# A change to a kernel

A Trainium2 kernel in raw Bass. Each change is traced through the code before it is run; then its result is given, and at the end why.

## The inputs

From the reference program:

~~~python
kernel_name = 'mk_xattn_seq_d2_seqx_r8_60ec42'
~~~

The reference program's inputs, by name, type and shape:

~~~text
x: float32 [8, 256, 256]
ctx_2048: float32 [8, 1601, 256]
mask_BxS2_bf1: bool [8, 1601]
L0_xattn_Wq: float32 [256, 256]
L0_xattn_Wk: float32 [256, 256]
L0_xattn_Wv: float32 [256, 256]
L0_xattn_Wo: float32 [256, 256]
L0_xattn_ln_gamma: float32 [256]
L0_xattn_ln_beta: float32 [256]
L0_xattn_gate: float32 [1]
L1_xattn_ln1_w: float32 [256]
L1_xattn_ln1_b: float32 [256]
L1_xattn_q_w: float32 [256, 256]
L1_xattn_q_b: float32 [256]
L1_xattn_k_w: float32 [256, 256]
L1_xattn_k_b: float32 [256]
L1_xattn_v_w: float32 [256, 256]
L1_xattn_v_b: float32 [256]
L1_xattn_cproj_w: float32 [256, 256]
L1_xattn_cproj_b: float32 [256]
L1_xattn_ln2_w: float32 [256]
L1_xattn_ln2_b: float32 [256]
L1_xattn_fc_w: float32 [256, 1024]
L1_xattn_fc_b: float32 [1024]
L1_xattn_proj_w: float32 [1024, 256]
L1_xattn_proj_b: float32 [256]
~~~

## The kernel

This version passes the check below. Parts that the changes do not touch are left out, as marked.

~~~python
from contextlib import ExitStack
import concourse.bass as bass
from concourse import mybir
F32 = mybir.dt.float32
BF16 = mybir.dt.bfloat16
ALU = mybir.AluOpType
ACT = mybir.ActivationFunctionType
AX = mybir.AxisListType
P = 128
B, T, S, D, H, DH, FF = 8, 256, 1601, 256, 16, 16, 1024
NT = -(-S // P)
LAST = S - (NT - 1) * P
FULL = (NT - 1) * P
CH = D // P
TT = T // P
HG = 4
NG = H // HG
VW = DH + 1
FT = FF // P
PARTS = ((0, 0), (0, 1), (1, 0), (1, 1), (0, 2), (2, 0))
RP = len(PARTS) * DH
RA = RP + 1
RB = RA + 3
CW = 401
CS = 400
LN_EPS = 1e-5
MASKED = -3.0e38
GELU_A, GELU_B = 0.7978845608028654, 0.044715
UNITS = NG * NT
LOOPS = 6
EARLY = 6
CHUNKS_AT = [[(1, 6)], [(1, 7)], [(1, 8)], [(1, 9), (1, 10)], [(1, 11)], [(1, 12), (1, 13)], [(1, 14)], [(1, 15)],
             [(2, 0)], [(2, 1)], [(2, 2)], [(2, 3)], [(2, 4), (2, 5)]]
MAXIMA_AT = {9: ("MX", 1), 22: ("MX", 2), 35: ("MX", 3), 48: ("MX", 4)}
VALUES_AT = {34: ("V", 0), 36: ("V", 1), 38: ("V", 2), 42: ("V", 3), 45: ("V", 4), 49: ("V", 5), 51: ("V", 6)}
# ... lines 36 to 47 left out
APPLY_AT = {0: 0, 4: 1, 6: 2, 7: 3, 8: 4, 10: 5, 11: 6}
STATS_AT = {31: 0, 32: 1, 34: 2, 36: 3, 37: 4, 42: 5, 43: 6}
CTX_LOAD_AT = (43, 22)
FETCHES = ((slice(0, 8), 2), (slice(8, 12), 3), (slice(12, 16), 4))
class Block:
    def __init__(self, n0, i, prep, prep_b, post, post_b):
        self.n0, self.i, self.par = n0, i, n0 % 2
        self.n = n0 + 2 * i
        self.prep, self.prep_b, self.post, self.post_b = prep, prep_b, post, post_b
        self.attends = 0 <= n0 < 16
        at = {}
# ... lines 59 to 66 left out
        self.at = {u: at[u] for u in sorted(at)}
        self.misc0 = 0
    def misc(self, piece):
        return self.misc0 + self.pieces.index(piece)
    def group(self, g):
        return 4 * self.n + g
    def split(self, o):
        return 9 * (self.n + 1) + o
    def split_ever(self, o):
        return self.n0 >= 0 or o >= 2
    def split_buffer(self, o):
        return (9 * (self.n0 + 1) + o) % 2
    def split_uses(self, o):
        return 9 * self.i + (9 * (self.n0 + 1) + o) // 2
    def uses_through(self, o, buf):
        s = 9 * (self.n0 + 1) + o
        last = s if s % 2 == buf else s - 1
        return 9 * self.i + last // 2 + 1
ORDER = {-1: (0, 0, None, 0), 0: (0, 1, None, 0), 1: (1, 0, 0, 0), 2: (0, 2, 0, 1), 3: (1, 1, 1, 0),
         14: (1, 7, 0, 7), 15: (None, 0, 1, 6), 16: (None, 0, 1, 7)}
def make_block(n0, i):
    prep, pb, post, qb = ORDER[n0]
    at_zero = {n: Block(n, 0, *ORDER[n]) for n in ORDER}
    count = {n: len(b.pieces) for n, b in at_zero.items()}
    blk = Block(n0, i, prep, pb + i, post, qb + i)
    per_loop = count[2] + count[3]
    if n0 <= 3:
        blk.misc0 = sum(count[n] for n in range(-1, n0)) + per_loop * i
    else:
        blk.misc0 = sum(count[n] for n in range(-1, 2)) + per_loop * LOOPS + sum(count[n] for n in range(14, n0))
    return blk
def walk(engine, visit):
    for n0 in (-1, 0, 1):
        visit(make_block(n0, 0))
    with engine.Fori(0, LOOPS) as i:
        for n0 in (2, 3):
            visit(make_block(n0, i))
    for n0 in (14, 15, 16):
        visit(make_block(n0, 0))
def split_no(piece):
    return 4 if piece[0] == "Q" else piece[2] + 5 * piece[1]
def chunk_cols(c):
    return 4 * P if c < 3 else LAST
def unit_chunks(blk, u):
    if not blk.attends:
        return []
    through = NG + 2 if blk.n0 < 15 else NG
    return [(u // NT + ahead, c) for ahead, c in CHUNKS_AT[u % NT] if u // NT + ahead < through]
FIRST_CHUNKS = [(NG, c) for c in range(16)] + [(NG + 1, c) for c in range(EARLY)]
def tile_pair(k):
    return range(2 * k, min(2 * k + 2, NT))
def tile_rows(j):
    return P if j < NT - 1 else LAST
def build(nc, x, ctx, mask, Wq0, Wk0, Wv0, Wo0, gamma0, beta0, gate, ln1_w, ln1_b, q_w, q_b, k_w, k_b, v_w, v_b,
          o_w, o_b, ln2_w, ln2_b, fc_w, fc_b, pj_w, pj_b, out):
    scr_k = nc.dram_tensor("scr_k", [CH, 3, P, S], BF16, kind="Internal").ap()
    scr_q = nc.dram_tensor("scr_q", [3, CH, P, T], BF16, kind="Internal").ap()
    scr_max = nc.dram_tensor("scr_max", [2, 3 * HG * TT, P], BF16, kind="Internal").ap()
    scr_mask = nc.dram_tensor("scr_mask", [B, S], BF16, kind="Internal").ap()
    scr_vb = nc.dram_tensor("scr_vb", [D], F32, kind="Internal").ap()
    scr_row = nc.dram_tensor("scr_row", [2, D], F32, kind="Internal").ap()
    es = ExitStack()
    with es:
        def sb(name, shape, dt=F32):
            return es.enter_context(nc.sbuf_tensor(name, shape, dt))
        def sem(name):
            return es.enter_context(nc.semaphore(name))
        wq = [sb(f"wq{l}", [P, CH, D]) for l in range(2)]
        wk = [sb(f"wk{l}", [P, CH, D]) for l in range(2)]
        wv = [sb(f"wv{l}", [P, CH, D]) for l in range(2)]
        wo = [sb(f"wo{l}", [P, NG, D]) for l in range(2)]
        wfc = sb("wfc", [P, CH, FF])
        wpj = sb("wpj", [P, FT, D])
        pj_bias = sb("pj_bias", [P, D])
        ident = sb("ident", [P, P])
        ident_h = sb("ident_h", [P, P], BF16)
        cols = sb("cols", [P, 41])
        c_g0, c_b0, c_w1, c_b1, c_w2, c_b2 = (cols[:, 2 * k:2 * k + 2] for k in range(6))
        kbias = [cols[:, 12:14], cols[:, 14:16]]
        qbias = [cols[:, 16:18], cols[:, 18:20]]
        ln_eps_col = cols[:, 38:39]
        tgate, neg_half = cols[:, 20:21], cols[:, 21:22]
        fcbias = cols[:, 22:30]
        vb_pad = [cols[:, 30:34], cols[:, 34:38]]
        bias_row = sb("bias_row", [1, 2, D])
        ctxn = sb("ctxn", [P, NT, D])
        ctxt = sb("ctxt", [P, NT, CH, P])
        vals = [sb(f"vals{k}", [P, NT, H, VW]) for k in range(2)]
        parts = [sb(f"parts{k}", [P, 3, 4 * P], BF16) for k in range(2)]
        rest = sb("rest", [P, 2, 4 * P])
# ... lines 157 to 162 left out
        max_rows = sb("max_rows", [3 * 8, P], BF16)
        o_raw = sb("o_raw", [P, T])
        o_den = sb("o_den", [P, T])
        o_t = sb("o_t", [P, NG, T])
        xin = [sb(f"xin{k}", [P, TT, D]) for k in range(2)]
        x1 = sb("x1", [P, TT, D])
# ... lines 169 to 172 left out
        z = sb("z", [P, 2, T])
        z2 = sb("z2", [P, 2, T])
        g_t = sb("g_t", [P, FT, T])
        y = sb("y", [P, TT, D])
        st = sb("st", [P, NT, 6])
        mv = sb("mv", [P, NT, 2])
        rstd = sb("rstd", [P, NT])
# ... lines 180 to 184 left out
        p_sc = es.enter_context(nc.psum_tensor("p_sc", [P, 2, 512], F32))
        p_mx = es.enter_context(nc.psum_tensor("p_mx", [P, 2, 2, 512], F32))
        p_acc = es.enter_context(nc.psum_tensor("p_acc", [P, 512], F32))
        p_misc = es.enter_context(nc.psum_tensor("p_misc", [P, 512], F32))
# ... lines 189 to 203 left out
        pool_step = sem("pool_step")
# ... lines 205 to 211 left out
        den_step = sem("den_step")
        o_ready = sem("o_ready")
# ... lines 214 to 229 left out
        ctx_eps = sem("ctx_eps")
        ctx_rstd = sem("ctx_rstd")
        ctx_normed = sem("ctx_normed")
        ln_stats = [sem(f"ln_stats{k}") for k in range(2)]
        ln_var = [sem(f"ln_var{k}") for k in range(2)]
        ln_eps = [sem(f"ln_eps{k}") for k in range(2)]
        ln_rstd = [sem(f"ln_rstd{k}") for k in range(2)]
        ln_done = [sem(f"ln_done{k}") for k in range(2)]
        kept = sem("kept")
        hid_biased = sem("hid_biased")
        square_ready = sem("square_ready")
        cube_ready = sem("cube_ready")
        tanh_ready = sem("tanh_ready")
        gelu_ready = sem("gelu_ready")
        y_out = sem("y_out")
        block = es.enter_context(nc.Block())
        raw = ctxt[:, :, :, :].rearrange("p a b c -> p (a b c)")
        raw_qkv = [raw[:, 512 * k:512 * k + 512].rearrange("p (c i) -> p c i", c=CH) for k in range(3)]
        raw_o = raw[:, 1536:2560].rearrange("p (c g q d) -> p c g q d", c=CH, g=NG, q=HG)
        N_RAW, N_LOAD = 3 + 2 * 16, 15 + 8 + 4
        LOADED, RAW_LOADED = 16 * N_LOAD, 16 * N_RAW
        def hold(engine, signal, value):
            if not isinstance(value, int):
                value = engine.to_reg(value)
            engine.wait_ge(const_made, 1)
            engine.wait_ge(signal, value)
        def attended_batch(blk):
            return {0: 0, 1: 1, 2: blk.i, 3: blk.i + 2, 14: 6, 15: 7}[blk.n0]
        def next_ctx(blk):
            if blk.n0 == 3:
                j = blk.i + 3
                return (j - j // B).with_bounds(min_val=2, max_val=B - 1)
            return {-1: 1, 0: 0, 1: 2, 2: blk.i + 1}[blk.n0]
        def next_prep_b(blk):
            return blk.i + (2 if blk.n0 == 1 else 3)
        def ctx_load(sp, blk_b, after_misc):
            if after_misc is not None:
                hold(sp, misc_ready, after_misc)
            sp.dma_start(ctxn[:, 0:NT - 1, :], ctx[blk_b, 0:FULL, :].rearrange("(p j) d -> p j d", j=NT - 1)
                         ).then_inc(ctx_in, 16)
            sp.dma_start(ctxn[0:LAST, NT - 1, :], ctx[blk_b, FULL:S, :]).then_inc(ctx_in, 16)
        @block.sync
        def _(sp):
# ... lines 273 to 291 left out
            with nc.allow_non_contiguous_dma(reason="a vector from columns, once"):
                sp.dma_start(scr_vb.rearrange("(c p) -> p c", p=P), cols[:, 39:41]).then_inc(vb_moved, 16)
                sp.wait_ge(vb_moved, 16)
                for q in range(HG):
# ... lines 296 to 337 left out
            def maxima_move(blk, g):
                G = blk.group(g)
                slot = g % 2
                hold(sp, misc_saved, blk.misc(("MX", g)) + 1)
                if blk.n0 > 0 or (blk.n0 == 0 and g >= 2):
                    hold(sp, max_in, 16 * (G - 1))
                sp.dma_start(scr_max[slot], max_rows[:, :]).then_inc(max_out, 16)
                hold(sp, max_out, 16 * (G + 1))
                heads = slice(HG * (g % NG), HG * (g % NG) + HG)
                sp.dma_start(qst[RA:RB, heads, :].rearrange("k h t -> k (h t)"),
                             scr_max[slot].rearrange("(k a) t -> k (a t)", k=3)).then_inc(max_in, 16)
            def visit(blk):
                n = blk.n
                if 0 <= blk.n0 < 16:
                    maker = Block(blk.n0 - 1, blk.i, None, 0, None, 0)
                    fetch_stacks(n, maker, 2, attended_batch(blk), blk.n0 == 0)
                if blk.n0 == 0:
                    sp.dma_start(xin[1][:, :, :], x[1].rearrange("(p t) d -> p t d", t=TT)).then_inc(x_in, 16)
                units = range(UNITS) if blk.attends else [u for u in blk.at]
                for u in units:
                    piece = blk.at.get(u)
                    kind = piece[0] if piece else None
                    if kind in ("K", "Q"):
                        split_out(blk, piece)
                    if piece == ("WO", 1) and blk.post == 0 and blk.prep == 0:
                        hold(sp, misc_saved, blk.misc(piece) + 1)
                        sp.dma_start(xin[1][:, :, :], x[blk.prep_b].rearrange("(p t) d -> p t d", t=TT)
                                     ).then_inc(x_in, 16)
                    if kind == "MX":
                        if blk.post == 1 and piece[1] == NG:
                            hold(sp, y_out, 16 * (blk.post_b + 1))
                        maxima_move(blk, piece[1])
                    if blk.n0 < 14 and (u == CTX_LOAD_AT[blk.par] if blk.attends else piece == ("T", NT // 2)):
                        ctx_load(sp, next_ctx(blk), blk.misc(("T", NT // 2)) + 1)
                    if piece == ("PJ", 1):
                        hold(sp, misc_saved, blk.misc(piece) + 1)
                        sp.dma_start(out[blk.post_b].rearrange("(p t) d -> p t d", t=TT), y[:, :, :]
                                     ).then_inc(y_out, 16)
                    if blk.prep is not None and (u == 26 if blk.attends else piece == ("Q",)):
                        fetch_stacks(n + 1, blk, 0, blk.prep_b, blk.n0 < 0)
                    if blk.prep is not None and (u == 40 if blk.attends else piece == ("K", 1, 3)):
                        fetch_stacks(n + 1, blk, 1, blk.prep_b, blk.n0 < 0)
            walk(sp, visit)
            sp.wait_ge(y_out, 16 * B)
        def kept_at(blk, prep):
            return xin[0] if blk.n0 == (14 if prep == 1 else 16) else x1_kept
        @block.gpsimd
        def _(pool):
            pool.memset(ident[:, :], 0.0).then_inc(pool_step, 1)
            pool.memset(ident_h[:, :], 0.0).then_inc(pool_step, 1)
            pool.wait_ge(pool_step, 2)
            for t in (ident, ident_h):
                pool.affine_select(out=t[:, :], in_=t[:, :], compare_op=ALU.not_equal, fill=1.0, base=0,
                                   pattern=[[-1, P]], channel_multiplier=1).then_inc(const_made, 1)
            pool.memset(raw[:, 1536:2560], 0.0).then_inc(const_made, 1)
            for l in range(2):
                pool.memset(wo[l][:, :, :], 0.0).then_inc(const_made, 1)
            pool.memset(ln_eps_col, LN_EPS).then_inc(pool_step, 1)
            pool.memset(neg_half, -0.5).then_inc(const_made, 1)
            pool.memset(vb_pad[0], 0.0).then_inc(const_made, 1)
            pool.memset(vb_pad[1], 0.0).then_inc(const_made, 1)
            for k in range(2):
                pool.memset(vals[k][:, :, :, DH], 1.0).then_inc(const_made, 1)
            pool.memset(ctxn[:, NT - 1, :], 0.0).then_inc(const_made, 1)
            pool.wait_ge(pool_step, 3)
            pool.wait_ge(const_made, 11)
            def split_low(blk, piece):
                o = split_no(piece)
                s, buf = blk.split(o), blk.split_buffer(o)
                w = chunk_cols(piece[2]) if piece[0] == "K" else 512
                pool.wait_ge(mid_ready, s + 1)
                pool.tensor_tensor(parts[buf][:, 2, 0:w], rest[:, buf, 0:w], parts[buf][:, 1, 0:w], ALU.subtract
                                   ).then_inc(low_ready, 1)
            def inverse_root(var, dst, b, var_sem, eps_sem, out_sem):
                pool.wait_ge(var_sem, b + 1)
                pool.tensor_tensor(dst, var, ln_eps_col.broadcast_to(list(dst.shape)), ALU.add).then_inc(eps_sem, 1)
                pool.wait_ge(eps_sem, b + 1)
                pool.tensor_tensor(dst, dst, neg_half.broadcast_to(list(dst.shape)), ALU.pow).then_inc(out_sem, 1)
            def visit(blk):
                units = range(UNITS) if blk.attends else [-1] + [u for u in blk.at]
                for u in units:
                    piece = blk.at.get(u)
                    if blk.prep == 0 and blk.n0 < 2 and u == (7 if blk.attends else -1):
                        inverse_root(mv[:, :, 1], rstd[:, :], blk.prep_b, ctx_var, ctx_eps, ctx_rstd)
                    if blk.n0 in (1, 3) and u == max(STATS_AT) + 2:
                        inverse_root(mv[:, :, 1], rstd[:, :], next_prep_b(blk), ctx_var, ctx_eps, ctx_rstd)
                    if blk.prep == 1 and u == 10:
                        inverse_root(mv2[:, :, 1], rstd2[:, :], blk.prep_b, ln_var[0], ln_eps[0], ln_rstd[0])
                    if blk.prep == 1 and u == 11:
                        pool.tensor_copy(kept_at(blk, blk.prep)[:, :, :], x1[:, :, :]).then_inc(kept, 1)
                    if blk.post == 1 and piece == ("WO", 1):
                        inverse_root(mv2[:, :, 1], rstd2[:, :], blk.post_b, ln_var[1], ln_eps[1], ln_rstd[1])
                        pool.wait_ge(ln_done[1], blk.post_b + 1)
                        pool.tensor_tensor(hid[:, :, :], hid[:, :, :],
                                           pj_bias[:, :].unsqueeze(1).broadcast_to([P, TT, D]), ALU.add
                                           ).then_inc(hid_biased, 1)
                    if piece and piece[0] in ("K", "Q"):
                        split_low(blk, piece)
            walk(pool, visit)
        def gelu_steps(blk, u, after):
            units = list(range(UNITS)) if blk.attends else list(blk.at)
            back = units.index(u) - ((1, 2, 3) if blk.attends else (0, 1, 1))[after]
            piece = blk.at.get(units[back]) if back >= 0 and blk.post == 1 else None
            return [piece[1]] if piece and piece[0] == "FC" else []
        @block.scalar
        def _(act):
            for w, src in ((wq[1], q_w), (wk[1], k_w), (wv[1], v_w)):
                act.dma_start(w[:, :, :], src.rearrange("(c i) o -> i c o", i=P)).then_inc(loaded, 16)
            act.dma_start(wfc[:, :, :], fc_w.rearrange("(c i) o -> i c o", i=P)).then_inc(loaded, 16)
            act.dma_start(wpj[:, :, :], pj_w.rearrange("(f i) o -> i f o", i=P)).then_inc(loaded, 16)
            act.dma_start(mask_u, mask).then_inc(loaded, 16)
            act.wait_ge(const_made, 8)
            with nc.allow_non_contiguous_dma(reason="a bias spread over the heads' rows, once"):
                for q in range(HG):
                    act.dma_start(wo[1][32 * q:32 * q + DH, :, :],
# ... lines 453 to 459 left out
            act.wait_ge(loaded, LOADED)
            act.activation(tgate, tgate, ACT.Tanh).then_inc(gate_ready, 1)
            def save_piece(blk, piece):
                kind, m = piece[0], blk.misc(piece)
# ... lines 464 to 473 left out
                elif kind == "K":
# ... lines 475 to 478 left out
                    act.activation(parts[buf][:, 0, 0:w], p_misc[:, 0:w], ACT.Identity,
                                   bias=kbias[blk.prep][:, piece[1]:piece[1] + 1]).then_inc(high_ready, 1)
                elif kind == "Q":
                    buf = blk.split_buffer(4)
                    act.wait_ge(parts_out[buf], 16 * blk.split_uses(4))
                    for c in range(CH):
                        ins = act.activation(parts[buf][:, 0, T * c:T * c + T], p_misc[:, T * c:T * c + T],
                                             ACT.Identity, bias=qbias[blk.prep][:, c:c + 1])
                    ins.then_inc(high_ready, 1)
                elif kind == "V":
                    k = piece[1]
                    dst = vals[1 - blk.par]
                    if k == 0 and blk.n0 >= 1:
                        act.wait_ge(weighed, UNITS * blk.n)
                    rows = tile_rows(2 * k)
                    js = slice(2 * k, min(2 * k + 2, NT))
                    nj = js.stop - js.start
                    act.activation(dst[0:rows, js, :, 0:DH],
                                   p_misc[0:rows, 0:D * nj].rearrange("p (j h d) -> p j h d", j=nj, h=H),
                                   ACT.Copy).then_inc(misc_saved, 1)
# ... lines 499 to 501 left out
                elif kind == "FC":
                    k, b = piece[1], blk.post_b
                    if k:
                        act.wait_ge(gelu_ready, 4 * b + k)
                    for a in range(2):
                        f = 2 * k + a
                        ins = act.activation(z[:, a, :], p_misc[:, T * a:T * a + T], ACT.Identity,
                                             bias=fcbias[:, f:f + 1])
                    ins.then_inc(misc_saved, 1)
                    act.wait_ge(misc_saved, m + 1)
                    act.activation(z2[:, :, :], z[:, :, :], ACT.Square).then_inc(square_ready, 1)
            def tanh(blk, k):
                act.wait_ge(cube_ready, 4 * blk.post_b + k + 1)
                act.activation(z2[:, :, :], z2[:, :, :], ACT.Tanh, scale=GELU_A * GELU_B).then_inc(tanh_ready, 1)
            def exps(blk, u):
                j, rows = u % NT, tile_rows(u % NT)
                for half in range(2):
                    k = 104 * blk.n + 2 * u + half
                    act.wait_ge(scores_ready, k + 1)
                    if half == 0 and (blk.n0 > 0 or u >= 2):
                        act.wait_ge(weighed, UNITS * blk.n + u - 1)
                    act.activation(prob[0:rows, u % 2, 2 * half:2 * half + 2, :].rearrange("p h t -> p (h t)"),
                                   p_sc[0:rows, half, :], ACT.Exp).then_inc(exp_done, 1)
            def save_sums(G, through):
                act.wait_ge(weighed, through)
                if not isinstance(G, int) or G:
                    act.wait_ge(o_ready, G)
                act.activation(o_raw[:, :], p_acc[:, 0:T], ACT.Copy).then_inc(acc_saved, 1)
            def visit(blk):
                units = range(UNITS) if blk.attends else list(blk.at)
                for u in (units if blk.attends else [0, *units]):
                    if blk.attends:
                        exps(blk, u)
                    if u % NT == 0 and (blk.attends and (blk.n0 > 0 or u) or (blk.n0 == 16 and u == 0)):
                        g = u // NT
                        save_sums(blk.group(g) - 1, UNITS * blk.n + u)
                    piece = blk.at.get(u)
                    for k in gelu_steps(blk, u, 1) if u in units else []:
                        tanh(blk, k)
                    if piece and piece[0] not in ("MX", "WO", "PJ"):
                        save_piece(blk, piece)
# ... lines 543 to 552 left out
        def _(dve):
# ... lines 554 to 564 left out
            dve.memset(qbias[0], 0.0).then_inc(bias_saved, 1)
            dve.tensor_copy(cols[:, 39:41], p_misc[:, 2:4]).then_inc(bias_saved, 1)
            dve.tensor_tensor(qbias[1], p_misc[:, 4:6], qbias[1], ALU.add).then_inc(bias_saved, 1)
            dve.tensor_tensor(fcbias, p_misc[:, 8:16], fcbias, ALU.add).then_inc(bias_saved, 1)
            dve.wait_ge(bias_saved, 5)
            scale = float(DH) ** -0.5
            dve.tensor_scalar(qbias[1], qbias[1], scale, None, ALU.mult).then_inc(folded, 1)
            for c in range(CH):
                dve.tensor_scalar(wk[0][:, c, :], wk[0][:, c, :], c_g0[:, c:c + 1], None, ALU.mult).then_inc(folded, 1)
                dve.tensor_scalar(wv[0][:, c, :], wv[0][:, c, :], c_g0[:, c:c + 1], None, ALU.mult).then_inc(folded, 1)
                dve.tensor_scalar(wq[0][:, c, :], wq[0][:, c, :], scale, None, ALU.mult).then_inc(folded, 1)
                dve.tensor_scalar(wq[1][:, c, :], wq[1][:, c, :], c_w1[:, c:c + 1], scale, ALU.mult, ALU.mult
                                  ).then_inc(folded, 1)
                dve.tensor_scalar(wfc[:, c, :], wfc[:, c, :], c_w2[:, c:c + 1], None, ALU.mult).then_inc(folded, 1)
            dve.wait_ge(row_summed, 1)
            dve.tensor_copy(bias_row[:, 0, :], p_misc[0:1, 0:D]).then_inc(row_saved, 1)
            dve.tensor_tensor(bias_row[:, 1, :], p_misc[0:1, D:2 * D], y[0:1, 0, :], ALU.add).then_inc(row_saved, 1)
            def reduce_chunk(blk, g, c):
                k = 16 * blk.group(g) + c
                dve.wait_ge(chunk_ready, k + 1)
                dve.tensor_reduce(maxes[:, c:c + 1], p_mx[:, c % 2, :, 0:CW], AX.XY, ALU.max).then_inc(chunk_done, 1)
                if c == 15:
                    split_maxima(blk.group(g))
            def split_maxima(G):
                dve.wait_ge(chunk_done, 16 * (G + 1))
# ... lines 590 to 593 left out
                dve.wait_ge(max_step, 4 * G + 2)
                dve.tensor_tensor(neg_max[:, :], neg_max[:, :], max_parts[:, 0, :], ALU.subtract).then_inc(max_step, 1)
                dve.wait_ge(max_step, 4 * G + 3)
                dve.tensor_copy(max_parts[:, 1, :], neg_max[:, :]).then_inc(max_step, 1)
                dve.wait_ge(max_step, 4 * G + 4)
                dve.tensor_tensor(max_parts[:, 2, :], neg_max[:, :], max_parts[:, 1, :], ALU.subtract
                                  ).then_inc(max_split, 1)
            def divide(G, g, step):
                if step == 0:
                    hold(dve, acc_saved, G + 1)
                    dve.stream_shuffle(o_den[:, :], o_raw[:, :], [DH] * 32).then_inc(den_step, 1)
                    return
                half = slice(P * (step - 1), P * step)
                dve.wait_ge(den_step, 3 * G + 1)
                dve.reciprocal(o_den[:, half], o_den[:, half]).then_inc(den_step, 1)
                if step == 2:
                    dve.wait_ge(den_step, 3 * G + 3)
                    dve.tensor_tensor(o_t[:, g, :], o_raw[:, :], o_den[:, :], ALU.mult).then_inc(o_ready, 1)
            def ctx_stat_tiles(blk, js, ahead):
                if js[0] == 0:
                    dve.wait_ge(ctx_in, 32 * (blk.n + 1 + ahead))
                    if blk.n0 < 0:
                        dve.wait_ge(const_made, 11)
                for j in js:
                    ins = dve.bn_stats(st[:, j, :], ctxn[:, j, :])
                if js[-1] == NT - 1:
                    ins.then_inc(ctx_stats, 1)
            def ctx_var_all(b):
                hold(dve, ctx_stats, b + 1)
                for j in range(NT):
                    ins = dve.bn_aggr(mv[:, j, :], st[:, j, :])
                ins.then_inc(ctx_var, 1)
            def ctx_apply(blk, js):
                if js[0] == 0:
                    dve.wait_ge(ctx_rstd, blk.prep_b + 1)
                for j in js:
                    dve.tensor_scalar(ctxn[:, j, :], ctxn[:, j, :], mv[:, j, 0:1], rstd[:, j:j + 1],
                                      ALU.subtract, ALU.mult).then_inc(ctx_normed, 1)
            def ln_rows(k, src, b):
                for t in range(TT):
                    ins = dve.bn_stats(st2[:, t, :], src[:, t, :])
                ins.then_inc(ln_stats[k], 1)
                hold(dve, ln_stats[k], b + 1)
                for t in range(TT):
                    ins = dve.bn_aggr(mv2[:, t, :], st2[:, t, :])
                ins.then_inc(ln_var[k], 1)
            def ln_apply(k, src, b):
                dve.wait_ge(ln_rstd[k], b + 1)
                for t in range(TT):
                    ins = dve.tensor_scalar(normed[:, t, :], src[:, t, :], mv2[:, t, 0:1], rstd2[:, t:t + 1],
                                            ALU.subtract, ALU.mult)
                ins.then_inc(ln_done[k], 1)
            def do_piece(blk, piece):
                kind, m = piece[0], blk.misc(piece)
                if kind == "MX":
                    dve.wait_ge(misc_ready, m + 1)
                    if blk.n0 >= 0:
                        dve.wait_ge(max_out, 16 * blk.group(piece[1]))
                    dve.tensor_copy(max_rows[:, :], p_misc[0:24, 0:P // 2].bitcast(BF16)).then_inc(misc_saved, 1)
                elif kind in ("K", "Q"):
                    o = split_no(piece)
                    s, buf = blk.split(o), blk.split_buffer(o)
                    bias = kbias[blk.prep][:, piece[1]:piece[1] + 1] if kind == "K" else None
                    w = chunk_cols(piece[2]) if kind == "K" else 512
                    dve.wait_ge(high_ready, s + 1)
                    if blk.split_ever(o):
                        dve.wait_ge(low_ready, s - 1)
                    if kind == "K":
                        dve.scalar_tensor_tensor(out=rest[:, buf, 0:w], in0=p_misc[:, 0:w], scalar=bias,
                                                 in1=parts[buf][:, 0, 0:w], op0=ALU.add, op1=ALU.subtract
                                                 ).then_inc(misc_saved, 1)
                    else:
                        for c in range(CH):
                            cs = slice(T * c, T * c + T)
                            ins = dve.scalar_tensor_tensor(out=rest[:, buf, cs], in0=p_misc[:, cs],
                                                           scalar=qbias[blk.prep][:, c:c + 1],
                                                           in1=parts[buf][:, 0, cs], op0=ALU.add, op1=ALU.subtract)
                        ins.then_inc(misc_saved, 1)
                    dve.wait_ge(misc_saved, m + 1)
                    dve.tensor_copy(parts[buf][:, 1, 0:w], rest[:, buf, 0:w]).then_inc(mid_ready, 1)
                elif kind == "WO":
                    t, b = piece[1], blk.post_b
                    dve.wait_ge(misc_ready, m + 1)
                    if blk.post == 0:
                        if t == 0 and blk.n0 != 1:
                            dve.wait_ge(kept, b)
                        if blk.n0 == 1:
                            dve.wait_ge(gate_ready, 1)
                        dve.scalar_tensor_tensor(out=x1[:, t, :], in0=p_misc[:, 0:D], scalar=tgate,
                                                 in1=xin[1 - blk.par][:, t, :], op0=ALU.mult, op1=ALU.add
                                                 ).then_inc(misc_saved, 1)
                    else:
                        if t == 0:
                            dve.wait_ge(kept, b + 1)
                        dve.tensor_tensor(hid[:, t, :], p_misc[:, 0:D], kept_at(blk, None)[:, t, :], ALU.add
                                          ).then_inc(misc_saved, 1)
                        if t == 1:
                            dve.wait_ge(misc_saved, m + 1)
                            ln_rows(1, hid, b)
                elif kind == "PJ":
                    t, b = piece[1], blk.post_b
                    dve.wait_ge(misc_ready, m + 1)
                    if t == 0:
                        dve.wait_ge(hid_biased, b + 1)
                        if blk.n0 == 16:
                            dve.wait_ge(y_out, 16 * b)
                    dve.scalar_tensor_tensor(out=y[:, t, :], in0=p_misc[:, 0:D], scalar=0.5, in1=hid[:, t, :],
                                             op0=ALU.mult, op1=ALU.add).then_inc(misc_saved, 1)
            def cube(blk, k):
                dve.wait_ge(square_ready, 4 * blk.post_b + k + 1)
                dve.scalar_tensor_tensor(out=z2[:, :, :], in0=z2[:, :, :], scalar=1.0 / GELU_B, in1=z[:, :, :],
                                         op0=ALU.add, op1=ALU.mult).then_inc(cube_ready, 1)
            def gelu(blk, k):
                dve.wait_ge(tanh_ready, 4 * blk.post_b + k + 1)
                dve.scalar_tensor_tensor(out=g_t[:, 2 * k:2 * k + 2, :], in0=z2[:, :, :], scalar=1.0, in1=z[:, :, :],
                                         op0=ALU.add, op1=ALU.mult).then_inc(gelu_ready, 1)
            def visit(blk):
                if not blk.attends and blk.prep == 0:
                    ctx_stat_tiles(blk, range(NT), 1)
                    ctx_var_all(blk.prep_b)
                    ctx_apply(blk, range(NT))
                if blk.n0 == 16:
                    for step in range(3):
                        divide(blk.group(0) - 1, NG - 1, step)
                for u in (range(UNITS) if blk.attends else list(blk.at)):
                    piece = blk.at.get(u)
                    cs = unit_chunks(blk, u)
                    if blk.attends and piece and piece[0] == "MX":
                        do_piece(blk, piece)
                    if cs:
                        reduce_chunk(blk, *cs[0])
                    divides = blk.attends and (blk.n0 > 0 or u >= NT)
                    if divides and u % NT in (1, 2):
                        divide(blk.group(u // NT) - 1, (u // NT - 1) % NG, u % NT)
                    if blk.n0 < 0 and piece and piece[0] == "MX":
                        for g, c in FIRST_CHUNKS:
                            reduce_chunk(blk, g, c)
                    if blk.n0 == 0:
                        if u <= 6:
                            ctx_stat_tiles(blk, tile_pair(u), 1)
                        if u == 6:
                            ctx_var_all(blk.prep_b)
                        if 8 <= u <= 14:
                            ctx_apply(blk, tile_pair(u - 8))
                    if blk.n0 == 2 and u in APPLY_AT:
                        ctx_apply(blk, tile_pair(APPLY_AT[u]))
                    if blk.n0 in (1, 3) and u in STATS_AT:
                        ctx_stat_tiles(blk, tile_pair(STATS_AT[u]), 2)
                    if blk.n0 in (1, 3) and u == max(STATS_AT) + 1:
                        ctx_var_all(next_prep_b(blk))
                    if blk.post == 1 and (u == 8 if blk.attends else piece == ("HT",)):
                        ln_apply(1, hid, blk.post_b)
                    if blk.prep == 1 and u == 10:
                        if blk.post == 1:
                            dve.wait_ge(ln_done[1], blk.post_b + 1)
                        else:
                            dve.wait_ge(misc_saved, blk.misc(("WO", 1)) + 1)
                        ln_rows(0, x1, blk.prep_b)
                    if blk.prep == 1 and u == 13:
                        if blk.post == 1:
                            dve.wait_ge(misc_saved, blk.misc(("HT",)) + 1)
                        ln_apply(0, x1, blk.prep_b)
                    for k in gelu_steps(blk, u, 2):
                        gelu(blk, k)
                    for k in gelu_steps(blk, u, 0):
                        cube(blk, k)
                    if piece and piece[0] in ("K", "Q", "WO", "PJ") or blk.n0 < 0 and piece[0] == "MX":
                        do_piece(blk, piece)
                    if len(cs) > 1:
                        reduce_chunk(blk, *cs[1])
                    if divides and u % NT == 0:
                        divide(blk.group(u // NT) - 1, (u // NT - 1) % NG, 0)
            walk(dve, visit)
        @block.tensor
        def _(pe):
# ... lines 769 to 805 left out
            def scores(blk, u):
                g, j = u // NT, u % NT
                rows = tile_rows(j)
                for half in range(2):
# ... lines 810 to 812 left out
                    if half == 0 and j == 0:
                        pe.wait_ge(max_in, 16 * (blk.group(g) + 1))
                    for q in range(2):
                        h = HG * g + 2 * half + q
# ... lines 817 to 819 left out
            def chunk(blk, g, c):
# ... lines 821 to 824 left out
                if c == 0 and gg != 1:
                    pe.wait_ge(k_in[max(gg - 1, 0)], 112 * (at + 1))
                    pe.wait_ge(q_in[max(gg - 1, 0)], 96 * (at + 1))
                h, t, half = HG * gg + c // 4, c // 2 % 2, c % 2
                for w in range(2):
# ... lines 830 to 833 left out
            def weigh(par, units_before, G, u, first):
                g, j = u // NT, u % NT
                rows = tile_rows(j)
                pe.wait_ge(exp_done, 2 * units_before + 2)
                if j == 0 and not first:
                    pe.wait_ge(acc_saved, G)
                for q in range(HG):
                    h = HG * g + q
                    ins = mm(p_acc[32 * q:32 * q + VW, 0:T],
                             vals[par][0:rows, j, h, :], prob[0:rows, u % 2, q, :],
                             start=(j == 0), stop=(j == NT - 1))
                ins.then_inc(weighed, 1)
            def do_piece(blk, piece):
# ... lines 847 to 849 left out
                if kind == "T":
                    k = piece[1]
                    js = range(2 * k, min(2 * k + 2, NT))
                    if blk.prep == 0:
                        pe.wait_ge(ctx_normed, NT * blk.prep_b + js[-1] + 1)
                    elif k == 0:
                        pe.wait_ge(ctx_in, 32 * (blk.n + 2))
# ... lines 857 to 876 left out
                elif kind in ("XT", "HT"):
                    if kind == "HT":
                        pe.wait_ge(ln_done[1], blk.post_b + 1)
                        src = normed
                    elif blk.prep == 1:
                        pe.wait_ge(ln_done[0], blk.prep_b + 1)
                        src = normed
                    else:
                        pe.wait_ge(x_in, 16 * (blk.prep_b + 1))
                        src = xin[1 - blk.par]
                    for c in range(CH):
# ... lines 888 to 895 left out
                elif kind == "WO":
                    t = piece[1]
                    pe.wait_ge(o_ready, blk.group(0))
                    pe.wait_ge(rows_placed, 32)
                    for g in range(NG):
# ... lines 901 to 908 left out
                elif kind == "PJ":
                    t = piece[1]
                    pe.wait_ge(gelu_ready, 4 * (blk.post_b + 1))
                    for f in range(FT):
                        ins = mm(p_misc[:, 0:D], g_t[:, f, P * t:P * t + P], wpj[:, f, :],
                                 start=(f == 0), stop=(f == FT - 1))
                elif kind == "MX":
                    pe.wait_ge(max_split, blk.group(piece[1]) + 1)
                    ins = nc.tensor.transpose(p_misc[0:24, 0:P // 2].bitcast(BF16),
                                              max_parts[:, :, :].rearrange("p k a -> p (k a)"), ident_h[:, :])
                ins.then_inc(misc_ready, 1)
            def weigh_last_of_before(blk):
                weigh(1 - blk.par, UNITS * blk.n - 1, 0, UNITS - 1, False)
            def visit(blk):
                for u in (range(UNITS) if blk.attends else list(blk.at)):
                    piece = blk.at.get(u)
                    cs = unit_chunks(blk, u)
                    if blk.attends:
                        scores(blk, u)
                        if piece and piece[0] == "MX":
                            do_piece(blk, piece)
                        if cs:
                            chunk(blk, *cs[0])
                        if piece and piece[0] != "MX":
                            do_piece(blk, piece)
                        if u == 0:
                            if blk.n0 > 0:
                                weigh_last_of_before(blk)
                        else:
                            weigh(blk.par, UNITS * blk.n + u - 1, blk.group((u - 1) // NT), u - 1,
                                  blk.n0 == 0 and u == 1)
                        if len(cs) > 1:
                            chunk(blk, *cs[1])
                    elif blk.n0 == 16 and u == list(blk.at)[0]:
                        weigh_last_of_before(blk)
                    if blk.n0 < 0 and piece[0] == "MX":
                        for g, c in FIRST_CHUNKS:
                            chunk(blk, g, c)
                    if piece and not blk.attends:
                        do_piece(blk, piece)
            walk(pe, visit)
_INS = ['x', 'ctx_2048', 'mask_BxS2_bf1', 'L0_xattn_Wq', 'L0_xattn_Wk', 'L0_xattn_Wv', 'L0_xattn_Wo',
# ... lines 951 to 954 left out
def kernel(**inputs):
# ... lines 956 to 961 left out
    for name in _INS:
# ... lines 963 to 966 left out
        args.append(nc.dram_tensor(f"in_{name}_dram", a.shape, _mybir.dt.from_np(a.dtype), kind="ExternalInput").ap())
    args.append(nc.dram_tensor("out_0_dram", (B, T, D), F32, kind="ExternalOutput").ap())
# ... lines 969 to 972 left out
~~~

## The check

Each version is built for the chip and then run in the instruction-level simulator with its race detector on. The run must end, and the outputs must be finite and agree with the reference within bounds. A version can fail by a data race, a semaphore race, a deadlock, NaN or inf, wrong values, a read of memory that it has not written, or a refusal by the build. The simulator fills memory that was never written with NaN and refuses most reads of bytes that still belong to an earlier tile. The race detector takes semaphore waits and drains, with what follows from them, as order. Queue order serves between TensorE's matmuls and transposes, except in the row-tile case below; on another engine it does not order a compute instruction's write after an earlier compute instruction's read, whatever the distance. It also counts as data races, when nothing orders them, two engines on one PSUM bank and 32-partition quadrant, reads included; two matmuls from different row tiles of one tiling mode into one bank and quadrant; and two Pool instructions in which different Q7 cores both read or both write the same 16 partitions, the cores being counted from each operand's start partition. A wait on an engine's compute instruction covers its earlier compute instructions. Most reads of SBUF or PSUM bytes last written under another tensor's name are refused, padding included.

## Change 1, to the kernel above

~~~diff
--- before.py
+++ after.py
@@ -140,11 +140,11 @@
         pj_bias = sb("pj_bias", [P, D])
         ident = sb("ident", [P, P])
         ident_h = sb("ident_h", [P, P], BF16)
-        cols = sb("cols", [P, 41])
+        cols = sb("cols", [P, 42])
         c_g0, c_b0, c_w1, c_b1, c_w2, c_b2 = (cols[:, 2 * k:2 * k + 2] for k in range(6))
         kbias = [cols[:, 12:14], cols[:, 14:16]]
         qbias = [cols[:, 16:18], cols[:, 18:20]]
-        ln_eps_col = cols[:, 38:39]
+        ln_eps_col, one_col = cols[:, 38:39], cols[:, 41:42]
         tgate, neg_half = cols[:, 20:21], cols[:, 21:22]
         fcbias = cols[:, 22:30]
         vb_pad = [cols[:, 30:34], cols[:, 34:38]]
@@ -237,8 +237,10 @@
         ln_done = [sem(f"ln_done{k}") for k in range(2)]
         kept = sem("kept")
         hid_biased = sem("hid_biased")
+        square_done = sem("square_done")
         square_ready = sem("square_ready")
         cube_ready = sem("cube_ready")
+        tanh_done = sem("tanh_done")
         tanh_ready = sem("tanh_ready")
         gelu_ready = sem("gelu_ready")
         y_out = sem("y_out")
@@ -381,11 +383,17 @@
             sp.wait_ge(y_out, 16 * B)
         def kept_at(blk, prep):
             return xin[0] if blk.n0 == (14 if prep == 1 else 16) else x1_kept
+        def gelu_steps(blk, u, after):
+            units = list(range(UNITS)) if blk.attends else list(blk.at)
+            back = units.index(u) - ((1, 2, 3) if blk.attends else (0, 1, 1))[after]
+            piece = blk.at.get(units[back]) if back >= 0 and blk.post == 1 else None
+            return [piece[1]] if piece and piece[0] == "FC" else []
         @block.gpsimd
         def _(pool):
             pool.memset(ident[:, :], 0.0).then_inc(pool_step, 1)
             pool.memset(ident_h[:, :], 0.0).then_inc(pool_step, 1)
-            pool.wait_ge(pool_step, 2)
+            pool.memset(one_col, 1.0).then_inc(pool_step, 1)
+            pool.wait_ge(pool_step, 3)
             for t in (ident, ident_h):
                 pool.affine_select(out=t[:, :], in_=t[:, :], compare_op=ALU.not_equal, fill=1.0, base=0,
                                    pattern=[[-1, P]], channel_multiplier=1).then_inc(const_made, 1)
@@ -399,7 +407,7 @@
             for k in range(2):
                 pool.memset(vals[k][:, :, :, DH], 1.0).then_inc(const_made, 1)
             pool.memset(ctxn[:, NT - 1, :], 0.0).then_inc(const_made, 1)
-            pool.wait_ge(pool_step, 3)
+            pool.wait_ge(pool_step, 4)
             pool.wait_ge(const_made, 11)
             def split_low(blk, piece):
                 o = split_no(piece)
@@ -413,8 +421,25 @@
                 pool.tensor_tensor(dst, var, ln_eps_col.broadcast_to(list(dst.shape)), ALU.add).then_inc(eps_sem, 1)
                 pool.wait_ge(eps_sem, b + 1)
                 pool.tensor_tensor(dst, dst, neg_half.broadcast_to(list(dst.shape)), ALU.pow).then_inc(out_sem, 1)
+            def ctx_apply(blk, js):
+                if js[0] == 0:
+                    hold(pool, ctx_rstd, blk.prep_b + 1)
+                for j in js:
+                    pool.tensor_scalar(ctxn[:, j, :], ctxn[:, j, :], mv[:, j, 0:1], rstd[:, j:j + 1],
+                                       ALU.subtract, ALU.mult).then_inc(ctx_normed, 1)
+            def cube(blk, k):
+                hold(pool, square_ready, 4 * blk.post_b + k + 1)
+                pool.tensor_tensor(z2[:, :, :], z2[:, :, :], z[:, :, :], ALU.mult).then_inc(cube_ready, 1)
+            def gelu(blk, k):
+                hold(pool, tanh_ready, 4 * blk.post_b + k + 1)
+                pool.tensor_tensor(g_t[:, 2 * k:2 * k + 2, :], z2[:, :, :], z[:, :, :], ALU.mult).then_inc(gelu_ready, 1)
+            def output(G, g):
+                pool.wait_ge(den_step, 3 * G + 3)
+                pool.tensor_tensor(o_t[:, g, :], o_raw[:, :], o_den[:, :], ALU.mult).then_inc(o_ready, 1)
             def visit(blk):
                 units = range(UNITS) if blk.attends else [-1] + [u for u in blk.at]
+                if blk.n0 == 16:
+                    output(blk.group(0) - 1, NG - 1)
                 for u in units:
                     piece = blk.at.get(u)
                     if blk.prep == 0 and blk.n0 < 2 and u == (7 if blk.attends else -1):
@@ -431,14 +456,22 @@
                         pool.tensor_tensor(hid[:, :, :], hid[:, :, :],
                                            pj_bias[:, :].unsqueeze(1).broadcast_to([P, TT, D]), ALU.add
                                            ).then_inc(hid_biased, 1)
+                    if blk.n0 < 0 and u < 0:
+                        ctx_apply(blk, range(NT))
+                    if blk.n0 == 0 and 8 <= u <= 14:
+                        ctx_apply(blk, tile_pair(u - 8))
+                    if blk.n0 == 2 and u in APPLY_AT:
+                        ctx_apply(blk, tile_pair(APPLY_AT[u]))
+                    if u >= 0:
+                        for k in gelu_steps(blk, u, 2):
+                            gelu(blk, k)
+                        for k in gelu_steps(blk, u, 0):
+                            cube(blk, k)
+                    if blk.attends and u % NT == 2 and (blk.n0 > 0 or u >= NT):
+                        output(blk.group(u // NT) - 1, (u // NT - 1) % NG)
                     if piece and piece[0] in ("K", "Q"):
                         split_low(blk, piece)
             walk(pool, visit)
-        def gelu_steps(blk, u, after):
-            units = list(range(UNITS)) if blk.attends else list(blk.at)
-            back = units.index(u) - ((1, 2, 3) if blk.attends else (0, 1, 1))[after]
-            piece = blk.at.get(units[back]) if back >= 0 and blk.post == 1 else None
-            return [piece[1]] if piece and piece[0] == "FC" else []
         @block.scalar
         def _(act):
             for w, src in ((wq[1], q_w), (wk[1], k_w), (wv[1], v_w)):
@@ -509,10 +542,15 @@
                                              bias=fcbias[:, f:f + 1])
                     ins.then_inc(misc_saved, 1)
                     act.wait_ge(misc_saved, m + 1)
-                    act.activation(z2[:, :, :], z[:, :, :], ACT.Square).then_inc(square_ready, 1)
+                    act.activation(z2[:, :, :], z[:, :, :], ACT.Square).then_inc(square_done, 1)
+                    act.wait_ge(square_done, 4 * b + k + 1)
+                    act.activation(z2[:, :, :], z2[:, :, :], ACT.Identity, bias=one_col, scale=GELU_B
+                                   ).then_inc(square_ready, 1)
             def tanh(blk, k):
                 act.wait_ge(cube_ready, 4 * blk.post_b + k + 1)
-                act.activation(z2[:, :, :], z2[:, :, :], ACT.Tanh, scale=GELU_A * GELU_B).then_inc(tanh_ready, 1)
+                act.activation(z2[:, :, :], z2[:, :, :], ACT.Tanh, scale=GELU_A).then_inc(tanh_done, 1)
+                act.wait_ge(tanh_done, 4 * blk.post_b + k + 1)
+                act.activation(z2[:, :, :], z2[:, :, :], ACT.Identity, bias=one_col).then_inc(tanh_ready, 1)
             def exps(blk, u):
                 j, rows = u % NT, tile_rows(u % NT)
                 for half in range(2):
@@ -606,9 +644,6 @@
                 half = slice(P * (step - 1), P * step)
                 dve.wait_ge(den_step, 3 * G + 1)
                 dve.reciprocal(o_den[:, half], o_den[:, half]).then_inc(den_step, 1)
-                if step == 2:
-                    dve.wait_ge(den_step, 3 * G + 3)
-                    dve.tensor_tensor(o_t[:, g, :], o_raw[:, :], o_den[:, :], ALU.mult).then_inc(o_ready, 1)
             def ctx_stat_tiles(blk, js, ahead):
                 if js[0] == 0:
                     dve.wait_ge(ctx_in, 32 * (blk.n + 1 + ahead))
@@ -623,12 +658,6 @@
                 for j in range(NT):
                     ins = dve.bn_aggr(mv[:, j, :], st[:, j, :])
                 ins.then_inc(ctx_var, 1)
-            def ctx_apply(blk, js):
-                if js[0] == 0:
-                    dve.wait_ge(ctx_rstd, blk.prep_b + 1)
-                for j in js:
-                    dve.tensor_scalar(ctxn[:, j, :], ctxn[:, j, :], mv[:, j, 0:1], rstd[:, j:j + 1],
-                                      ALU.subtract, ALU.mult).then_inc(ctx_normed, 1)
             def ln_rows(k, src, b):
                 for t in range(TT):
                     ins = dve.bn_stats(st2[:, t, :], src[:, t, :])
@@ -699,19 +728,10 @@
                             dve.wait_ge(y_out, 16 * b)
                     dve.scalar_tensor_tensor(out=y[:, t, :], in0=p_misc[:, 0:D], scalar=0.5, in1=hid[:, t, :],
                                              op0=ALU.mult, op1=ALU.add).then_inc(misc_saved, 1)
-            def cube(blk, k):
-                dve.wait_ge(square_ready, 4 * blk.post_b + k + 1)
-                dve.scalar_tensor_tensor(out=z2[:, :, :], in0=z2[:, :, :], scalar=1.0 / GELU_B, in1=z[:, :, :],
-                                         op0=ALU.add, op1=ALU.mult).then_inc(cube_ready, 1)
-            def gelu(blk, k):
-                dve.wait_ge(tanh_ready, 4 * blk.post_b + k + 1)
-                dve.scalar_tensor_tensor(out=g_t[:, 2 * k:2 * k + 2, :], in0=z2[:, :, :], scalar=1.0, in1=z[:, :, :],
-                                         op0=ALU.add, op1=ALU.mult).then_inc(gelu_ready, 1)
             def visit(blk):
                 if not blk.attends and blk.prep == 0:
                     ctx_stat_tiles(blk, range(NT), 1)
                     ctx_var_all(blk.prep_b)
-                    ctx_apply(blk, range(NT))
                 if blk.n0 == 16:
                     for step in range(3):
                         divide(blk.group(0) - 1, NG - 1, step)
@@ -733,10 +753,6 @@
                             ctx_stat_tiles(blk, tile_pair(u), 1)
                         if u == 6:
                             ctx_var_all(blk.prep_b)
-                        if 8 <= u <= 14:
-                            ctx_apply(blk, tile_pair(u - 8))
-                    if blk.n0 == 2 and u in APPLY_AT:
-                        ctx_apply(blk, tile_pair(APPLY_AT[u]))
                     if blk.n0 in (1, 3) and u in STATS_AT:
                         ctx_stat_tiles(blk, tile_pair(STATS_AT[u]), 2)
                     if blk.n0 in (1, 3) and u == max(STATS_AT) + 1:
@@ -753,10 +769,6 @@
                         if blk.post == 1:
                             dve.wait_ge(misc_saved, blk.misc(("HT",)) + 1)
                         ln_apply(0, x1, blk.prep_b)
-                    for k in gelu_steps(blk, u, 2):
-                        gelu(blk, k)
-                    for k in gelu_steps(blk, u, 0):
-                        cube(blk, k)
                     if piece and piece[0] in ("K", "Q", "WO", "PJ") or blk.n0 < 0 and piece[0] == "MX":
                         do_piece(blk, piece)
                     if len(cs) > 1:
~~~

### Trace

1. Hunks in order.
- `cols` grows from 41 to 42 columns, and `one_col` is column 41.
- New semaphores `square_done` and `tanh_done`.
- `gelu_steps` moves above the Pool program, text unchanged.
- Pool adds `memset(one_col, 1.0)`; the `pool_step` waits go 2→3 and 3→4.
- Pool gains `ctx_apply` (ctxn, mv, rstd, ctx_normed), `cube` (z2, z), `gelu` (g_t), `output` (o_t, o_raw, o_den, o_ready), and calls to them.
- ACT: Square, then Identity with scale and bias; Tanh, then Identity with bias.
- DVE loses the final multiply of `divide`, `ctx_apply`, `cube`, `gelu` and their calls.

2. Constants. Three Pool memsets give `pool_step` 3, then `pool.wait_ge(pool_step, 3)`. The `ln_eps_col` memset makes 4, and `wait_ge(pool_step, 4)` follows. The printed uses of `pool_step` are all Pool's.
Could ACT read `one_col` unwritten? Every printed `const_made` increment comes after the wait for 3, and ACT executes `act.wait_ge(const_made, 8)` before any piece. The bytes are written under the name `cols`. Four more bytes per partition need no space sum.

3. Arithmetic. Before: z2 = z² + 1/B, times z, tanh with scale A·B. Now: z2 = B·z² + 1, times z, tanh with scale A; this is the same argument. Then tanh + 1, times z. The 0.5 is still in PJ. The values agree to rounding.

4. ACT's in-place chains. Square writes z2 and increments `square_done`; `act.wait_ge(square_done, 4 * b + k + 1)` precedes the Identity. With b=0, k=0 the wait is 1; b=7, k=3 gives 32, and 8 batches of 4 make 32 increments. Tanh repeats this with `tanh_done`. Only ACT increments either one. Each in-place read is fenced.

5. z and z2 between ACT and Pool. Cube waits `square_ready`, whose instruction follows both z writes. Tanh waits `cube_ready`; gelu waits `tanh_ready`.
Can the next FC overwrite z or z2 while Pool's gelu reads? For k of 1 to 3, `act.wait_ge(gelu_ready, 4 * b + k)` covers it. For k = 0 no such wait is printed; PE's PJ of the previous batch executed `pe.wait_ge(gelu_ready, 4 * (blk.post_b + 1))`, and the later FC matmul follows it on PE. ACT's wait for that FC is in the omitted part of save_piece. A printed path also exists: DVE's PJ waits `misc_ready`; the next batch's `ln_done[1]` is later on DVE, PE's HT waits it, and the FC result depends on HT.

6. g_t. Does Pool overwrite what PJ still reads? In the new batch Pool has executed `inverse_root(..., ln_var[1], ...)` at WO 1. `ln_var[1]` comes from DVE after its earlier `dve.wait_ge(misc_ready, m + 1)` for both PJ pieces. The old reads are therefore complete. PE reads the new values after `gelu_ready`, which Pool now increments.

7. o_den, o_raw, o_t. DVE gives `den_step` three increments per G: shuffle and two reciprocals. Pool waits 3G+3: G=0 gives 3, G=63 gives 192.
- o_raw: ACT's `save_sums(G)` waits `o_ready` ≥ G, so output(G-1) has been read out.
- o_den: the next shuffle holds `acc_saved` G+1, which comes after that same ACT wait; it therefore follows Pool's read.
- o_t: the old multiply sat directly after the step 2 reciprocal. Pool waits on that reciprocal, which carries all that DVE had waited on, including `misc_ready` of the WO pieces done by then. The exact WO units lie in left-out lines. Between old and new write no DVE wait other than `den_step` was dropped.
- Last: block 16 calls `output(blk.group(0) - 1, NG - 1)`, G=63, before its units; DVE performs the three steps at its top and ACT saves at u=0. The trigger `u % NT == 2` matches step 2 elsewhere, skipping u=2 of block 0 as `divides` does.

8. ctx_apply. Block -1: Pool's u=-1 runs the inverse root with b=0, then 13 tiles; `hold` waits `ctx_rstd` 1. Block 0: root at u=7, applies at 8..14, wait 2. Block 2 with i=0: wait 3, the root having run in block 1 at u=45; with i=5: prep_b=7, wait 8. Block 3 with i=5 makes root 8 with no apply, as before.
Does Pool write ctxn before bn_stats has read it? `ctx_rstd` follows `ctx_var`, and `ctx_var` follows DVE's `hold(dve, ctx_stats, b + 1)` over all tiles.

9. Removed DVE wait on `ctx_rstd`: st, mv and rstd now lack it. Is the next bn_stats write to st ordered after the previous bn_aggr read, or the next mv write after Pool's scalar reads? DVE's next `ctx_in` wait covers loads that follow `hold(sp, misc_ready, ...)` of the last T. That T, or PE's earlier T in program order, waited `ctx_normed` through the last tile, which is Pool's apply, itself after bn_aggr. For block 0 the count is 64, needing the load issued after block -1's last T. For block 1 it is 128, whose loads follow block 0's and block 1's T pieces. rstd is rewritten only after `ctx_var` of that later batch. All three close through `ctx_in`.

10. Other DVE write-after-read cases that might have leaned on the removed waits. maxes: DVE's `max_step` waits, such as `dve.wait_ge(max_step, 4 * G + 2)`, cover its read before the next group's writes. neg_max: `dve.wait_ge(chunk_done, 16 * (G + 1))` covers earlier DVE work every group. x1 and hid: many such waits lie between batches. mv2: `hold(dve, ln_stats[k], b + 1)` covers DVE's own scalar reads, and `ln_rstd` covers Pool's. rest: `low_ready` follows Pool's wait on `mid_ready`. Nothing printed loses its fence.

11. Can Pool's order deadlock? Attending blocks: cube at FC+1, ACT's tanh at FC+2, gelu at FC+3. At a unit Pool does roots, applies, gelu, cube and output, then split_low. A split at u needs DVE's piece at u and ACT's save at u, hence the tanh at u, whose cube Pool did at an earlier unit. DVE's K piece needs `low_ready` s-1, from two splits back. output at u=2 needs DVE's divide, which stands before DVE's do_piece; PE's chunk for it precedes PE's piece, so a WO waiting `o_ready` does not feed back. In block 2, apply precedes that unit's split and output, so T on PE gets its tiles.
Block 16 offsets are 0, 1, 1: ACT does tanh(k-1), then waits for gelu(k-1) in FC k; Pool does gelu(k-1) before cube(k). `if u >= 0` keeps -1 out of `units.index`. No cycle is seen.

12. Pool legality and core races. All new operands are SBUF fp32 starting at partition 0; the Trainium skill says GpSimd cannot access PSUM, and none of these is PSUM. Each core sees only its own 16 partitions in every instruction. The scalars `mv[:, j, 0:1]` and `rstd[:, j:j + 1]` share a dtype. Root to apply on Pool is fenced by the `ctx_rstd` hold.

13. Weighing. No fault was found. The riskiest new access is Pool's o_den and o_raw read against the next overwrite; `act.wait_ge(o_ready, G)` closes it. Next is mv and st reuse, closed by the `ctx_in` chain. The residue is the piece placement and waits in omitted lines. The forecast is a pass.

Verdict before the run: it passes the check (chance of passing: 85 in 100).

### Result

The version passed the check.

## Why change 1 passed

A near version was refused by the build:

~~~text
ValueError: I-1492: Engine Pool is invalid for TensorScalarPtr instruction. Must be DVE. A scalar_tensor_tensor runs only on the Vector engine (DVE), and the compiler refuses the program. Use nc.vector.scalar_tensor_tensor
  line 473, in _: walk(pool, visit)
  line 103, in walk: visit(make_block(n0, i))
  line 468, in visit: cube(blk, k)
  line 429, in cube: pool.scalar_tensor_tensor(out=z2[:, :, :], in0=z2[:, :, :], scalar=1.0 / GELU_B, in1=z[:, :, :],
~~~

From that version to this one (the hunks that bear on the fault; 4 others are left out):

~~~diff
--- before.py
+++ after.py
@@ -427,10 +430,8 @@
             def cube(blk, k):
                 hold(pool, square_ready, 4 * blk.post_b + k + 1)
-                pool.scalar_tensor_tensor(out=z2[:, :, :], in0=z2[:, :, :], scalar=1.0 / GELU_B, in1=z[:, :, :],
-                                          op0=ALU.add, op1=ALU.mult).then_inc(cube_ready, 1)
+                pool.tensor_tensor(z2[:, :, :], z2[:, :, :], z[:, :, :], ALU.mult).then_inc(cube_ready, 1)
             def gelu(blk, k):
                 hold(pool, tanh_ready, 4 * blk.post_b + k + 1)
-                pool.scalar_tensor_tensor(out=g_t[:, 2 * k:2 * k + 2, :], in0=z2[:, :, :], scalar=1.0, in1=z[:, :, :],
-                                          op0=ALU.add, op1=ALU.mult).then_inc(gelu_ready, 1)
+                pool.tensor_tensor(g_t[:, 2 * k:2 * k + 2, :], z2[:, :, :], z[:, :, :], ALU.mult).then_inc(gelu_ready, 1)
             def output(G, g):
                 pool.wait_ge(den_step, 3 * G + 3)
@@ -542,8 +543,13 @@
                     ins.then_inc(misc_saved, 1)
                     act.wait_ge(misc_saved, m + 1)
-                    act.activation(z2[:, :, :], z[:, :, :], ACT.Square).then_inc(square_ready, 1)
+                    act.activation(z2[:, :, :], z[:, :, :], ACT.Square).then_inc(square_done, 1)
+                    act.wait_ge(square_done, 4 * b + k + 1)
+                    act.activation(z2[:, :, :], z2[:, :, :], ACT.Identity, bias=one_col, scale=GELU_B
+                                   ).then_inc(square_ready, 1)
             def tanh(blk, k):
                 act.wait_ge(cube_ready, 4 * blk.post_b + k + 1)
-                act.activation(z2[:, :, :], z2[:, :, :], ACT.Tanh, scale=GELU_A * GELU_B).then_inc(tanh_ready, 1)
+                act.activation(z2[:, :, :], z2[:, :, :], ACT.Tanh, scale=GELU_A).then_inc(tanh_done, 1)
+                act.wait_ge(tanh_done, 4 * blk.post_b + k + 1)
+                act.activation(z2[:, :, :], z2[:, :, :], ACT.Identity, bias=one_col).then_inc(tanh_ready, 1)
             def exps(blk, u):
                 j, rows = u % NT, tile_rows(u % NT)
~~~

The easiest place to break was the instruction form, not the ordering. `cube` and `gelu` on DVE were `scalar_tensor_tensor`, an add and a multiply in one. The near version moved them to Pool in that form. The build refused it at `cube`, inside the loop's `visit(make_block(n0, i))`: "A scalar_tensor_tensor runs only on the Vector engine (DVE)". That rule comes from the message.

The passing version keeps only the product on Pool, `pool.tensor_tensor(z2[:, :, :], z2[:, :, :], z[:, :, :], ALU.mult)`, a form that `split_low` already used there. The adds move to ACT as `ACT.Identity` with `bias=one_col`. Since B·z² + 1 times z, with scale A, equals the former argument of tanh, the values hold.

The two added in-place ACT reads are fenced by `act.wait_ge(square_done, 4 * b + k + 1)` and the matching `tanh_done` wait. Pool starts only after `square_ready` or `tanh_ready`, each on the last ACT write.

The message's instruction name, TensorScalarPtr, does not bar every pointer scalar on Pool: `pool.tensor_scalar` in `ctx_apply` takes two and builds.

On a chip. No chip run of this version is shown, and a pass in the simulator leaves that open.

The trace in hindsight. The forecast was right. Steps 3, 4 and 11 decided it: equal arithmetic, fenced in-place ACT chains, and a Pool order without a cycle. Recounts agree: `square_done` reaches 32, `den_step` 192, and the `ctx_in` waits 64 and 128. Step 12 checked memory, dtype and cores, but never asked whether Pool may run each instruction form; that is the gap the near version exposes. Step 7 left the reuse of `o_t` to piece placement in left-out lines, and step 5 named a left-out wait but gave a printed path. The result settles both, and Pool's `tensor_scalar`, for this check only.

To carry over. When work moves from DVE to Pool, check that Pool accepts each instruction form: by the build's message `scalar_tensor_tensor` is DVE only. Where it is split, check the algebra and a wait for every new in-place step.
